# Startup rework of a raw Bass two-layer MLP with per-sample experts: PE and activation-table warm-up, a first weight chunk loaded and split in two halves, and a reordered closing stretch of layer 2

A Trainium2 kernel in raw Bass, reviewed for correctness before it was run.

## The reference

~~~python
import numpy as np
import jax
import jax.numpy as jnp
def _softmax(x, axis=-1):
    return jax.nn.softmax(x, axis=axis)
def _gelu(x):
    return jax.nn.gelu(x, approximate=True)
def _silu(x):
    return jax.nn.silu(x)
def _sigmoid(x):
    return jax.nn.sigmoid(x)
def _layernorm(x, axis=-1, eps=1e-05):
    m = jnp.mean(x, axis=axis, keepdims=True)
    v = jnp.var(x, axis=axis, keepdims=True)
    return (x - m) / jnp.sqrt(v + eps)
def _scatter_add(tgt, idx, src, axis=0):
    return tgt.at[idx].add(src)
def _segment_sum(src, seg, n):
    return jax.ops.segment_sum(src, seg, n)
kernel_name = 'mk_cond_resid_d1_seqx_r2_4b7b71'
def setup_inputs(seed: int=0):
    np.random.seed(seed)
    _w = jnp.asarray
    def _rec_inputs():
        import jax
        import jax.numpy as jnp
        _rk = jax.random.key(seed)
        x = -0.000125 + 0.9999 * jax.random.normal(jax.random.fold_in(_rk, 1), (16, 512, 512), jnp.float32)
        _lenS = 512 - jax.random.randint(jax.random.fold_in(_rk, 7), (16,), 0, max(1, 512 // 4) + 1, jnp.int32)
        _lenS2 = 512 - jax.random.randint(jax.random.fold_in(_rk, 8), (16,), 0, max(1, 512 // 4) + 1, jnp.int32)
        itok_B_0_7 = jax.random.randint(jax.random.fold_in(_rk, 11), (16,), 0, 8, jnp.int32)
        return (x, itok_B_0_7)
    x, itok_B_0_7 = _rec_inputs()
    def _L0_cond_setup():
        import jax, jax.numpy as jnp
        import numpy as np
        IN, HID, OUT, PART, E = (512, 2048, 512, 128, 8)
        B, N = (16, 1024)
        key = jax.random.key(seed)
        ks = jax.random.split(key, 8)
        s1 = 1.0 / np.sqrt(IN)
        s2 = 1.0 / np.sqrt(HID)
        return {'x': jax.random.normal(ks[0], (B, N, IN), dtype=jnp.float32), 'indices': jax.random.randint(ks[1], (B,), 0, E, dtype=jnp.int64), 'W1': jax.random.uniform(ks[2], (IN, HID), jnp.float32, -s1, s1), 'b1': jax.random.uniform(ks[3], (HID,), jnp.float32, -s1, s1), 'W2': jax.random.uniform(ks[4], (HID, OUT - PART), jnp.float32, -s2, s2), 'b2': jax.random.uniform(ks[5], (OUT - PART,), jnp.float32, -s2, s2), 'We': jax.random.uniform(ks[6], (E, HID, PART), jnp.float32, -s2, s2), 'be': jax.random.uniform(ks[7], (E, PART), jnp.float32, -s2, s2)}
    _L0_cond_all = _L0_cond_setup()
    _L0_cond_in = {k: v for k, v in _L0_cond_all.items() if k in ('W1', 'b1', 'W2', 'b2', 'We', 'be')}
    del _L0_cond_all
    return {'x': x, 'itok_B_0_7': itok_B_0_7, 'L0_cond_W1': _L0_cond_in['W1'], 'L0_cond_b1': _L0_cond_in['b1'], 'L0_cond_W2': _L0_cond_in['W2'], 'L0_cond_b2': _L0_cond_in['b2'], 'L0_cond_We': _L0_cond_in['We'], 'L0_cond_be': _L0_cond_in['be']}
def reference(x, itok_B_0_7, L0_cond_W1, L0_cond_b1, L0_cond_W2, L0_cond_b2, L0_cond_We, L0_cond_be):
    import jax
    import jax.numpy as jnp
    def _L0_cond_ref(x, indices, W1, b1, W2, b2, We, be):
        import jax, jax.numpy as jnp
        import numpy as np
        IN, HID, OUT, PART, E = (512, 2048, 512, 128, 8)
        B, N = (16, 1024)
        h = jax.nn.gelu(jnp.einsum('bni,ih->bnh', x, W1) + b1, approximate=False)
        shared_x = jnp.einsum('bnh,ho->bno', h, W2) + b2
        We_sel = We[indices]
        be_sel = be[indices]
        expert_x = jnp.einsum('bnh,bhp->bnp', h, We_sel) + be_sel[:, None, :]
        return jnp.concatenate([shared_x, expert_x], axis=-1)
    x = x + _L0_cond_ref(x, itok_B_0_7, L0_cond_W1, L0_cond_b1, L0_cond_W2, L0_cond_b2, L0_cond_We, L0_cond_be)
    return x
_drawn_inputs = setup_inputs
def setup_inputs(seed=0):
    import zlib
    import numpy as np
    out = dict(_drawn_inputs(seed))
    spreads = {}
    factors = {'L0_cond_b1': 6.363, 'L0_cond_b2': 4.872, 'L0_cond_be': 8.0}
    for name, (base, spread) in spreads.items():
        noise = np.random.default_rng([zlib.crc32(name.encode()), seed]).standard_normal(out[name].shape)
        drawn = base * np.exp(spread * noise) if base else spread * noise
        out[name] = jnp.asarray(drawn.astype(out[name].dtype))
    for name, factor in factors.items():
        out[name] = (out[name] * factor).astype(out[name].dtype)
    return out
~~~

## The kernel before

This version passed the check below.

~~~python
from contextlib import ExitStack
import concourse.bass as bass
from concourse import mybir
P = 128
B, N, IN, HID, OUT = 16, 512, 512, 2048, 512
PART, E = 128, 8
SHARED = OUT - PART
KC = IN // P
HT = HID // P
OT = OUT // P
ST = SHARED // P
WCOLS = IN + SHARED
W_RING = 4
H_BANKS = 4
HF_RING = 2
H_RING = 3
LAG = 2
EG = 4
GT = HT // EG
EARLY_W = W_RING + LAG + GT
F32 = mybir.dt.float32
F32R = mybir.dt.float32r
I32 = mybir.dt.int32
ALU = mybir.AluOpType
ACT = mybir.ActivationFunctionType
def build(nc, x, idx, w, we, b1, b2, be, out):
    with ExitStack() as ctx:
        def sb(name, shape, dt):
            return ctx.enter_context(nc.sbuf_tensor(name, shape, dt))
        def sem(name):
            return ctx.enter_context(nc.semaphore(name))
        w_hi = sb("w_hi", [P, HT, WCOLS], F32R)
        w_lo = sb("w_lo", [P, HT, WCOLS], F32R)
        e_hi = sb("e_hi", [P, EG, GT * PART], F32R)
        e_lo = sb("e_lo", [P, EG, GT * PART], F32R)
        w_raw = sb("w_raw", [P, W_RING, WCOLS], F32)
        e_raw = sb("e_raw", [P, EG, GT * PART], F32)
        x_raw = sb("x_raw", [P, 2, KC, N], F32)
        x_hi = sb("x_hi", [P, KC, N], F32R)
        x_lo = sb("x_lo", [P, KC, N], F32R)
        h_f32 = sb("h_f32", [P, HF_RING, N], F32)
        h_hi = sb("h_hi", [P, H_RING, N], F32R)
        h_lo = sb("h_lo", [P, H_RING, N], F32R)
        out_sb = sb("out_sb", [P, OT, N], F32)
        b1_sb = sb("b1_sb", [P, HT], F32)
        b2_sb = sb("b2_sb", [P, ST], F32)
        be_sb = sb("be_sb", [P, 2], F32)
        h_ps = ctx.enter_context(nc.psum_tensor("h_ps", [P, H_BANKS, N], F32))
        out_ps = ctx.enter_context(nc.psum_tensor("out_ps", [P, OT, N], F32))
        first_x_loaded = [sem(f"first_x_loaded{k}") for k in range(KC)]
        x_loaded = [sem("x_loaded_even"), sem("x_loaded_odd")]
        w_loaded = [sem(f"w_loaded{r}") for r in range(W_RING)]
        e_loaded = sem("e_loaded")
        biases_loaded = sem("biases_loaded")
        out_stored = [sem(f"out_stored{o}") for o in range(OT)]
        x_hi_done = sem("x_hi_done")
        x_lo_done = sem("x_lo_done")
        w_hi_done = sem("w_hi_done")
        w_lo_done = sem("w_lo_done")
        e_hi_done = sem("e_hi_done")
        e_lo_done = sem("e_lo_done")
        h_hi_done = sem("h_hi_done")
        h_lo_done = sem("h_lo_done")
        layer1_done = sem("layer1_done")
        layer2_done = sem("layer2_done")
        out_summed = sem("out_summed")
        out_ready = sem("out_ready")
        block = ctx.enter_context(nc.Block())
        def x_full(b, par):
            return 8 * b + 8 * par
        @block.sync
        def _(sp):
            def load_w(m):
                if m >= W_RING:
                    sp.wait_ge(w_lo_done, m - W_RING + 1)
                sp.dma_start(w_raw[:, m % W_RING, :], w[m]).then_inc(w_loaded[m % W_RING], 16)
            def load_x(b, par):
                sp.dma_start(x_raw[:, par], x[bass.ds(b, 1)].rearrange("a p k n -> (a p) k n")).then_inc(x_loaded[par], 16)
            def expert_of(b):
                return sp.value_load(idx[0:1, bass.ds(b, 1)], min_val=0, max_val=E - 1)
            def load_expert(e, par):
                sp.dma_start(e_raw[:, :, :],
                             we[bass.ds(e, 1)].rearrange("a p (g n) -> (a p) g n", g=EG)).then_inc(e_loaded, 16)
                sp.dma_start(be_sb[:, par:par + 1],
                             be[bass.ds(e, 1)].rearrange("a p n -> (a p) n")).then_inc(e_loaded, 16)
            def store(b):
                for o in range(OT):
                    sp.wait_ge(out_ready, OT * b + o + 1)
                    sp.dma_start(out[bass.ds(b, 1), o].rearrange("a p n -> (a p) n"),
                                 out_sb[:, o, :]).then_inc(out_stored[o], 16)
            sp.dma_start(x_raw[:, 0, 0], x[0, :, 0]).then_inc(first_x_loaded[0], 16)
            load_w(0)
            for k in range(1, KC):
                sp.dma_start(x_raw[:, 0, k], x[0, :, k]).then_inc(first_x_loaded[k], 16)
            sp.dma_start(b1_sb[:, :], b1).then_inc(biases_loaded, 16)
            load_w(1)
            load_expert(expert_of(0), 0)
            for m in range(2, W_RING):
                load_w(m)
            sp.dma_start(b2_sb[:, :], b2).then_inc(biases_loaded, 16)
            for m in range(W_RING, EARLY_W):
                load_w(m)
            e = expert_of(1)
            sp.wait_ge(e_lo_done, EG)
            load_expert(e, 1)
            for m in range(EARLY_W, HT):
                load_w(m)
            load_x(1, 1)
            store(0)
            with sp.Fori(0, B // 2 - 1) as pair:
                for par in (1, 0):
                    b = 2 * pair + 2 - par
                    sp.wait_ge(out_ready, OT * b)
                    load_x(b + 1, 1 - par)
                    e = expert_of(b + 1)
                    sp.wait_ge(e_lo_done, EG * b + EG)
                    load_expert(e, 1 - par)
                    store(b)
            store(B - 1)
            for o in range(OT):
                sp.wait_ge(out_stored[o], 16 * B)
        @block.scalar
        def _(act):
            def x_split(b, par, k):
                if isinstance(b, int) and b == 0:
                    act.wait_ge(first_x_loaded[k], 16)
                elif k == 0:
                    act.wait_ge(x_loaded[par], x_full(b, par))
                    act.wait_ge(layer1_done, HT * b)
                nc.scalar.activation(x_hi[:, k], x_raw[:, par, k], ACT.Copy).then_inc(x_hi_done, 1)
            def w_split(m):
                act.wait_ge(w_loaded[m % W_RING], 16 * (m // W_RING + 1))
                nc.scalar.activation(w_hi[:, m], w_raw[:, m % W_RING], ACT.Copy).then_inc(w_hi_done, 1)
            def e_split(b, g, first=False):
                act.wait_ge(e_loaded, 32 * b + 32)
                if not first:
                    if g < EG - 1:
                        act.wait_ge(layer2_done, (HT - 1) * (b - 1) + GT * (g + 1))
                    else:
                        act.wait_ge(out_summed, OT * b)
                nc.scalar.activation(e_hi[:, g], e_raw[:, g], ACT.Copy).then_inc(e_hi_done, 1)
            def gelu(b, m):
                act.wait_ge(layer1_done, HT * b + m + 1)
                if m >= HF_RING:
                    act.wait_ge(h_lo_done, HT * b + m - HF_RING + 1)
                if m >= H_RING:
                    act.wait_ge(layer2_done, (HT - 1) * b + m - H_RING + 1)
                bank, bias = h_ps[:, m % H_BANKS], b1_sb[:, m:m + 1]
                nc.scalar.activation(h_f32[:, m % HF_RING], bank, ACT.Gelu, bias=bias)
                nc.scalar.activation(h_hi[:, m % H_RING], bank, ACT.Gelu, bias=bias).then_inc(h_hi_done, 1)
            def batch(b, par, first=False, last=False):
                for m in range(HT):
                    gelu(b, m)
                    if first and m + LAG + 1 < HT:
                        w_split(m + LAG + 1)
                    if first and m in (1, 2):
                        e_split(b, m, first=True)
                    if m == 3:
                        e_split(b, EG - 1, first=first)
                    if m > 3 and m % GT == 3 and not last:
                        e_split(b + 1, m // GT - 1)
                if not last:
                    for k in range(KC):
                        x_split(b + 1, 1 - par, k)
            x_split(0, 0, 0)
            w_split(0)
            for k in range(1, KC):
                x_split(0, 0, k)
            w_split(1)
            e_split(0, 0, first=True)
            w_split(2)
            act.wait_ge(biases_loaded, 32)
            batch(0, 0, first=True)
            with act.Fori(0, B // 2 - 1) as pair:
                batch(2 * pair + 1, 1)
                batch(2 * pair + 2, 0)
            batch(B - 1, 1, last=True)
        @block.vector
        def _(dve):
            def x_split(b, par, k):
                dve.wait_ge(x_hi_done, KC * b + k + 1)
                nc.vector.tensor_tensor(x_lo[:, k], x_raw[:, par, k], x_hi[:, k].bitcast(F32),
                                        ALU.subtract).then_inc(x_lo_done, 1)
            def w_split(m):
                dve.wait_ge(w_hi_done, m + 1)
                nc.vector.tensor_tensor(w_lo[:, m], w_raw[:, m % W_RING], w_hi[:, m].bitcast(F32),
                                        ALU.subtract).then_inc(w_lo_done, 1)
            def e_split(b, g):
                dve.wait_ge(e_hi_done, EG * b + g + 1)
                nc.vector.tensor_tensor(e_lo[:, g], e_raw[:, g], e_hi[:, g].bitcast(F32),
                                        ALU.subtract).then_inc(e_lo_done, 1)
            def h_split(b, m):
                dve.wait_ge(h_hi_done, HT * b + m + 1)
                nc.vector.tensor_tensor(h_lo[:, m % H_RING], h_f32[:, m % HF_RING],
                                        h_hi[:, m % H_RING].bitcast(F32), ALU.subtract).then_inc(h_lo_done, 1)
            def finish(b, par, first=False):
                for o in range(OT):
                    dve.wait_ge(out_summed, OT * b + o + 1)
                    if not first:
                        dve.wait_ge(out_stored[o], 16 * b)
                    bias = b2_sb[:, o:o + 1] if o < ST else be_sb[:, par:par + 1]
                    nc.vector.scalar_tensor_tensor(out_sb[:, o], out_ps[:, o], bias, x_raw[:, par, o],
                                                   ALU.add, ALU.add).then_inc(out_ready, 1)
            def batch(b, par, first=False, last=False):
                for m in range(HT):
                    h_split(b, m)
                    if first and m + LAG + 1 < HT:
                        w_split(m + LAG + 1)
                    if first and m in (1, 2):
                        e_split(b, m)
                    if m == 3:
                        e_split(b, EG - 1)
                    if m > 3 and m % GT == 3 and not last:
                        e_split(b + 1, m // GT - 1)
                if not last:
                    for k in range(KC):
                        x_split(b + 1, 1 - par, k)
                finish(b, par, first)
            x_split(0, 0, 0)
            w_split(0)
            for k in range(1, KC):
                x_split(0, 0, k)
            w_split(1)
            e_split(0, 0)
            w_split(2)
            dve.wait_ge(biases_loaded, 32)
            batch(0, 0, first=True)
            with dve.Fori(0, B // 2 - 1) as pair:
                batch(2 * pair + 1, 1)
                batch(2 * pair + 2, 0)
            batch(B - 1, 1, last=True)
        @block.tensor
        def _(pe):
            def product(ps, hi, lo, v_hi, v_lo, start, stop):
                nc.tensor.matmul(ps, hi, v_hi, start=start, stop=False)
                nc.tensor.matmul(ps, hi, v_lo, start=False, stop=False)
                return nc.tensor.matmul(ps, lo, v_hi, start=False, stop=stop)
            def layer1(b, m, first):
                if first:
                    pe.wait_ge(w_lo_done, m + 1)
                if m >= H_BANKS:
                    pe.wait_ge(h_hi_done, HT * b + m - H_BANKS + 1)
                for k in range(KC):
                    if m == 0:
                        pe.wait_ge(x_lo_done, KC * b + k + 1)
                    c = slice(k * P, (k + 1) * P)
                    last = product(h_ps[:, m % H_BANKS], w_hi[:, m, c], w_lo[:, m, c],
                                   x_hi[:, k], x_lo[:, k], k == 0, k == KC - 1)
                last.then_inc(layer1_done, 1)
            def layer2(m, o):
                if o < ST:
                    hi, lo, c = w_hi[:, m], w_lo[:, m], slice(IN + o * P, IN + (o + 1) * P)
                else:
                    hi, lo, c = e_hi[:, m // GT], e_lo[:, m // GT], slice(m % GT * PART, (m % GT + 1) * PART)
                return product(out_ps[:, o], hi[:, c], lo[:, c], h_hi[:, m % H_RING], h_lo[:, m % H_RING],
                               m == 0, m == HT - 1)
            def layer2_inputs(b, m):
                pe.wait_ge(h_lo_done, HT * b + m + 1)
                if m % GT == 0:
                    pe.wait_ge(e_lo_done, EG * b + m // GT + 1)
            def batch(b, first=False):
                for m in range(HT):
                    layer1(b, m, first)
                    if m < LAG:
                        continue
                    layer2_inputs(b, m - LAG)
                    for o in range(OT):
                        if m == LAG and not first:
                            pe.wait_ge(out_ready, OT * (b - 1) + o + 1)
                        last = layer2(m - LAG, o)
                    last.then_inc(layer2_done, 1)
                layer2_inputs(b, HT - 2)
                for o in range(OT):
                    last = layer2(HT - 2, o)
                    if o == OT - 1:
                        last.then_inc(layer2_done, 1)
                    if o == 0:
                        layer2_inputs(b, HT - 1)
                    layer2(HT - 1, o).then_inc(out_summed, 1)
            batch(0, first=True)
            with pe.Fori(1, B) as b:
                batch(b)
def kernel(x, itok_B_0_7, L0_cond_W1, L0_cond_b1, L0_cond_W2, L0_cond_b2, L0_cond_We, L0_cond_be):
    import numpy as np
    import concourse.bacc as bacc
    from concourse.bass_utils import run_bass_kernel_spmd
    def rows(a, n):
        return np.asarray(a).reshape(n, P, -1)
    w1 = rows(L0_cond_W1, KC).reshape(KC, P, HT, P).transpose(2, 1, 0, 3).reshape(HT, P, IN)
    w2 = rows(L0_cond_W2, HT)
    arrays = {
        "x": np.asarray(x).reshape(B, N, KC, P).transpose(0, 3, 2, 1),
        "idx": np.asarray(itok_B_0_7).reshape(1, B),
        "w": np.concatenate([w1, w2], axis=2),
        "we": np.asarray(L0_cond_We).reshape(E, HT, P, PART).transpose(0, 2, 1, 3).reshape(E, P, HID),
        "b1": np.asarray(L0_cond_b1).reshape(HT, P).T,
        "b2": np.asarray(L0_cond_b2).reshape(ST, P).T,
        "be": np.asarray(L0_cond_be).reshape(E, P, 1),
    }
    arrays = {f"{k}_dram": np.ascontiguousarray(a) for k, a in arrays.items()}
    nc = bacc.Bacc("TRN2", target_bir_lowering=False, num_devices=1)
    args = [nc.dram_tensor(k, a.shape, mybir.dt.from_np(a.dtype), kind="ExternalInput").ap()
            for k, a in arrays.items()]
    out = nc.dram_tensor("out_dram", (B, OT, P, N), F32, kind="ExternalOutput").ap()
    build(nc, *args, out)
    got = run_bass_kernel_spmd(nc, [arrays], core_ids=[0]).results[0]["out_dram"]
    return got.transpose(0, 3, 1, 2).reshape(B, N, OUT)
~~~

## The change

The change shortens the kernel's cold start and the end of each batch. A zeroed bf16 tile feeds ten dummy matmuls, so that the PE clock is warm when real work arrives, and a one-column Gelu that brings in the activation table early. The first weight chunk is loaded and split as a W1 half and a W2 half, so layer 1 can begin once W1 alone is ready, and the `w_hi_done` and `w_lo_done` counts move up by one. At the end of each batch the last layer-2 step runs two output tiles behind the one before it, which gives the last `h` split time to finish while PE stays busy.

~~~diff
--- before.py
+++ after.py
@@ -14,14 +14,15 @@
 H_BANKS = 4
 HF_RING = 2
 H_RING = 3
 LAG = 2
+WARM = 10
 EG = 4
 GT = HT // EG
 EARLY_W = W_RING + LAG + GT
 F32 = mybir.dt.float32
 F32R = mybir.dt.float32r
-I32 = mybir.dt.int32
+BF16 = mybir.dt.bfloat16
 ALU = mybir.AluOpType
 ACT = mybir.ActivationFunctionType
 def build(nc, x, idx, w, we, b1, b2, be, out):
     with ExitStack() as ctx:
@@ -44,16 +45,19 @@
         out_sb = sb("out_sb", [P, OT, N], F32)
         b1_sb = sb("b1_sb", [P, HT], F32)
         b2_sb = sb("b2_sb", [P, ST], F32)
         be_sb = sb("be_sb", [P, 2], F32)
+        warm = sb("warm", [P, N], BF16)
         h_ps = ctx.enter_context(nc.psum_tensor("h_ps", [P, H_BANKS, N], F32))
         out_ps = ctx.enter_context(nc.psum_tensor("out_ps", [P, OT, N], F32))
         first_x_loaded = [sem(f"first_x_loaded{k}") for k in range(KC)]
         x_loaded = [sem("x_loaded_even"), sem("x_loaded_odd")]
         w_loaded = [sem(f"w_loaded{r}") for r in range(W_RING)]
+        first_w2_loaded = sem("first_w2_loaded")
         e_loaded = sem("e_loaded")
         biases_loaded = sem("biases_loaded")
         out_stored = [sem(f"out_stored{o}") for o in range(OT)]
+        warm_zeroed = sem("warm_zeroed")
         x_hi_done = sem("x_hi_done")
         x_lo_done = sem("x_lo_done")
         w_hi_done = sem("w_hi_done")
         w_lo_done = sem("w_lo_done")
@@ -71,9 +75,9 @@
         @block.sync
         def _(sp):
             def load_w(m):
                 if m >= W_RING:
-                    sp.wait_ge(w_lo_done, m - W_RING + 1)
+                    sp.wait_ge(w_lo_done, m - W_RING + 2)
                 sp.dma_start(w_raw[:, m % W_RING, :], w[m]).then_inc(w_loaded[m % W_RING], 16)
             def load_x(b, par):
                 sp.dma_start(x_raw[:, par], x[bass.ds(b, 1)].rearrange("a p k n -> (a p) k n")).then_inc(x_loaded[par], 16)
             def expert_of(b):
@@ -88,12 +92,13 @@
                     sp.wait_ge(out_ready, OT * b + o + 1)
                     sp.dma_start(out[bass.ds(b, 1), o].rearrange("a p n -> (a p) n"),
                                  out_sb[:, o, :]).then_inc(out_stored[o], 16)
             sp.dma_start(x_raw[:, 0, 0], x[0, :, 0]).then_inc(first_x_loaded[0], 16)
-            load_w(0)
+            sp.dma_start(w_raw[:, 0, :IN], w[0, :, :IN]).then_inc(w_loaded[0], 16)
             for k in range(1, KC):
                 sp.dma_start(x_raw[:, 0, k], x[0, :, k]).then_inc(first_x_loaded[k], 16)
             sp.dma_start(b1_sb[:, :], b1).then_inc(biases_loaded, 16)
+            sp.dma_start(w_raw[:, 0, IN:], w[0, :, IN:]).then_inc(first_w2_loaded, 16)
             load_w(1)
             load_expert(expert_of(0), 0)
             for m in range(2, W_RING):
                 load_w(m)
@@ -127,11 +132,14 @@
                 elif k == 0:
                     act.wait_ge(x_loaded[par], x_full(b, par))
                     act.wait_ge(layer1_done, HT * b)
                 nc.scalar.activation(x_hi[:, k], x_raw[:, par, k], ACT.Copy).then_inc(x_hi_done, 1)
-            def w_split(m):
-                act.wait_ge(w_loaded[m % W_RING], 16 * (m // W_RING + 1))
-                nc.scalar.activation(w_hi[:, m], w_raw[:, m % W_RING], ACT.Copy).then_inc(w_hi_done, 1)
+            def w_split(m, c=slice(0, WCOLS)):
+                if c.start:
+                    act.wait_ge(first_w2_loaded, 16)
+                else:
+                    act.wait_ge(w_loaded[m % W_RING], 16 * (m // W_RING + 1))
+                nc.scalar.activation(w_hi[:, m, c], w_raw[:, m % W_RING, c], ACT.Copy).then_inc(w_hi_done, 1)
             def e_split(b, g, first=False):
                 act.wait_ge(e_loaded, 32 * b + 32)
                 if not first:
                     if g < EG - 1:
@@ -161,12 +169,15 @@
                         e_split(b + 1, m // GT - 1)
                 if not last:
                     for k in range(KC):
                         x_split(b + 1, 1 - par, k)
+            act.wait_ge(warm_zeroed, 1)
+            nc.scalar.activation(warm[:, 0:1], warm[:, 1:2], ACT.Gelu)
             x_split(0, 0, 0)
-            w_split(0)
+            w_split(0, slice(0, IN))
             for k in range(1, KC):
                 x_split(0, 0, k)
+            w_split(0, slice(IN, WCOLS))
             w_split(1)
             e_split(0, 0, first=True)
             w_split(2)
             act.wait_ge(biases_loaded, 32)
@@ -180,11 +191,11 @@
             def x_split(b, par, k):
                 dve.wait_ge(x_hi_done, KC * b + k + 1)
                 nc.vector.tensor_tensor(x_lo[:, k], x_raw[:, par, k], x_hi[:, k].bitcast(F32),
                                         ALU.subtract).then_inc(x_lo_done, 1)
-            def w_split(m):
-                dve.wait_ge(w_hi_done, m + 1)
-                nc.vector.tensor_tensor(w_lo[:, m], w_raw[:, m % W_RING], w_hi[:, m].bitcast(F32),
+            def w_split(m, c=slice(0, WCOLS)):
+                dve.wait_ge(w_hi_done, 1 if c.stop == IN else m + 2)
+                nc.vector.tensor_tensor(w_lo[:, m, c], w_raw[:, m % W_RING, c], w_hi[:, m, c].bitcast(F32),
                                         ALU.subtract).then_inc(w_lo_done, 1)
             def e_split(b, g):
                 dve.wait_ge(e_hi_done, EG * b + g + 1)
                 nc.vector.tensor_tensor(e_lo[:, g], e_raw[:, g], e_hi[:, g].bitcast(F32),
@@ -215,12 +226,14 @@
                 if not last:
                     for k in range(KC):
                         x_split(b + 1, 1 - par, k)
                 finish(b, par, first)
+            nc.vector.memset(warm[:, :], 0.0).then_inc(warm_zeroed, 1)
             x_split(0, 0, 0)
-            w_split(0)
+            w_split(0, slice(0, IN))
             for k in range(1, KC):
                 x_split(0, 0, k)
+            w_split(0, slice(IN, WCOLS))
             w_split(1)
             e_split(0, 0)
             w_split(2)
             dve.wait_ge(biases_loaded, 32)
@@ -236,9 +249,9 @@
                 nc.tensor.matmul(ps, hi, v_lo, start=False, stop=False)
                 return nc.tensor.matmul(ps, lo, v_hi, start=False, stop=stop)
             def layer1(b, m, first):
                 if first:
-                    pe.wait_ge(w_lo_done, m + 1)
+                    pe.wait_ge(w_lo_done, m + 2 if m else 1)
                 if m >= H_BANKS:
                     pe.wait_ge(h_hi_done, HT * b + m - H_BANKS + 1)
                 for k in range(KC):
                     if m == 0:
@@ -269,15 +282,20 @@
                             pe.wait_ge(out_ready, OT * (b - 1) + o + 1)
                         last = layer2(m - LAG, o)
                     last.then_inc(layer2_done, 1)
                 layer2_inputs(b, HT - 2)
-                for o in range(OT):
-                    last = layer2(HT - 2, o)
-                    if o == OT - 1:
-                        last.then_inc(layer2_done, 1)
-                    if o == 0:
+                for o in range(OT + LAG):
+                    if o < OT:
+                        last = layer2(HT - 2, o)
+                        if o == OT - 1:
+                            last.then_inc(layer2_done, 1)
+                    if o == LAG:
                         layer2_inputs(b, HT - 1)
-                    layer2(HT - 1, o).then_inc(out_summed, 1)
+                    if o >= LAG:
+                        layer2(HT - 1, o - LAG).then_inc(out_summed, 1)
+            pe.wait_ge(warm_zeroed, 1)
+            for _ in range(WARM):
+                nc.tensor.matmul(h_ps[:, H_BANKS - 1], warm[:, :P], warm[:, :], start=True, stop=True)
             batch(0, first=True)
             with pe.Fori(1, B) as b:
                 batch(b)
 def kernel(x, itok_B_0_7, L0_cond_W1, L0_cond_b1, L0_cond_W2, L0_cond_b2, L0_cond_We, L0_cond_be):
~~~

## The check

The check is the build for the chip, then a run in the instruction-level simulator with its race detector on. The run must end, and the outputs must be finite and agree with the reference within bounds. The ways it can end:

A. it passes
B. a data race: two accesses to the same memory (SBUF, PSUM or DRAM) that nothing orders, a PSUM bank conflict among them
C. a semaphore race: a wait that different increments can meet, or an increment or clear that is not ordered with a wait and can change what the wait sees
D. deadlock or hang: instructions wait on each other for ever, whether the build finds the cycle, the simulator stops, or the run times out
E. NaN or inf turns up in an output or on the way
F. wrong values: finite, but they differ from the reference by more than the check allows
G. a read of memory that was never written or still holds another tile's data, or an access out of bounds
H. the build refuses the kernel: no space, an operand or instruction that the hardware rules do not allow, or a check of the builder such as low-precision accumulation
I. the chip stops the program with an error

## The review, before the run

**`warm` (new, SBUF, least trusted).** There are three users.
- DVE writes the whole tile: `nc.vector.memset(warm[:, :], 0.0).then_inc(warm_zeroed, 1)`.
- ACT waits `warm_zeroed >= 1`, then runs `nc.scalar.activation(warm[:, 0:1], warm[:, 1:2], ACT.Gelu)`. It reads column 1 and writes column 0.
- PE waits for the same `warm_zeroed >= 1`, then ten times runs `nc.tensor.matmul(h_ps[:, H_BANKS - 1], warm[:, :P], warm[:, :], ...)`. Column 0 is in both the stationary and the moving operand.

The memset is ordered before both users. Nothing orders the two users against each other. The Gelu carries no `then_inc`, and PE's first later wait on anything that follows it in ACT's stream is `w_lo_done >= 1` in `layer1(0, 0)`, after all ten warm-up matmuls. ACT waits for nothing from PE before the Gelu.

One semaphore value releases both, so an ACT write of `warm[:, 0]` is concurrent with PE reads of `warm[:, 0]`. The Trainium skill (architecture overview) says engines run in parallel and synchronise only through semaphores. Gelu(0) is 0, so the numbers would not change, but a race detector judges accesses and not values. A separate destination for the Gelu would have avoided the overlap.

**`h_ps` bank 3.** The warm-up matmuls write it with `start=True`. Layer 1 at `m = 3` restarts it on the same in-order engine. ACT reads it only after `layer1_done >= 4`. Safe.

**First chunk counts.** `w_hi_done` and `w_lo_done` go 1 (W1 half), 2 (W2 half), then `m + 2`.
- DVE waits `1 if c.stop == IN else m + 2`, which is 1, 2, 3 and so on. Correct.
- PE waits 1 for `m = 0` and `m + 2` after that. Its first use of the W2 half is `layer2(0, o)`, after `layer1(0, 2)` has waited for 4. Safe.
- `load_w(4)` waits `w_lo_done >= 2`, so both halves of slot 0 have been consumed before reuse. Later slots wait `m - 2`, which is the right chunk.
- `w_loaded[0]` gets 16 from the W1 half and reaches 32 with chunk 4. The W2 half has its own `first_w2_loaded`. No increments mix.

**Deadlock.** ACT and DVE issue the startup splits in the same order. SP issues x0, W1 half, x1 to x3, b1, W2 half and w1 with no wait that depends on later work. `warm_zeroed` comes from DVE's first instruction. No cycle.

**Closing stretch.** The order is (14,0), (14,1), (14,2), then the `h_lo` wait for 15, then (15,0), (14,3), (15,1), (15,2), (15,3).
- Each bank gets step 14 before step 15, and `stop` falls on 15.
- `out_summed` rises 4 per batch, in output order.
- `layer2_done` rises 14 + 1 = 15 = `HT - 1`, which matches the unchanged waits.
- The `h` split for 15 needs only `layer2_done >= 15b + 13`, so the earlier wait on `h_lo_done` cannot lock.
- DVE reads bank `o` after PE's last write there. The next batch waits `out_ready` before overwriting it.

**Space and dtypes.** SBUF comes to about 212,050 bytes per partition, against about 212,992 usable (208 KiB, by the Trainium skill's SBUF page). Tight, but it fits. PSUM is unchanged at 8 banks. A bf16 matmul into fp32 PSUM is legal, and the tile is fully initialised. The Gelu without an explicit bias is a new call form with a slight build risk.

**Numerics.** The real products and their operands are unchanged, as is the per-bank accumulation order.

The only unclosed place is the shared column 0 of `warm`.

Chances: A 8%, B 84%, C 2%, D 1%, E 0.5%, F 0.5%, G 1%, H 2.5%, I 0.5%.

Forecast: B.

## The result

The version failed with a data race.

~~~text
RaceCondition: Single-core race (core 0)
READ(warm) without proper synchronization with prior op WRITE(warm) which is Activation instruction #1, but this READ is only synchronized with Activation instructions through #0.
Prior Instruction I-297 : ACT Activation wait:S[warm_zeroed]>=1 out=[dt.bfloat16@warm_set:[[512, 128], [1, 1]]] in=[dt.bfloat16@warm_set+1:[[512, 128], [1, 1]], 0, 1, 0] func=ActivationFunctionType.Gelu 
Current Instruction I-1256 :  PE Matmult wait:S[warm_zeroed]>=1 out=[dt.float32@h_ps_set+1536:[[2048, 128], [1, 512]]] in=[dt.bfloat16@warm_set:[[512, 128], [1, 512]], dt.bfloat16@warm_set:[[512, 128], [1, 128]]] start_tensor_calc=True stop_tensor_calc=True tile_size=(128, 128) tile_position=(0, 0) 
~~~

## The repair

A later version passed the same check. Against the failing version:

~~~diff
--- before.py
+++ after.py
@@ -47,6 +47,7 @@
         b2_sb = sb("b2_sb", [P, ST], F32)
         be_sb = sb("be_sb", [P, 2], F32)
         warm = sb("warm", [P, N], BF16)
+        gelu_warm = sb("gelu_warm", [P, 1], F32)
         h_ps = ctx.enter_context(nc.psum_tensor("h_ps", [P, H_BANKS, N], F32))
         out_ps = ctx.enter_context(nc.psum_tensor("out_ps", [P, OT, N], F32))
         first_x_loaded = [sem(f"first_x_loaded{k}") for k in range(KC)]
@@ -171,7 +172,7 @@
                     for k in range(KC):
                         x_split(b + 1, 1 - par, k)
             act.wait_ge(warm_zeroed, 1)
-            nc.scalar.activation(warm[:, 0:1], warm[:, 1:2], ACT.Gelu)
+            nc.scalar.activation(gelu_warm[:, :], warm[:, 0:1], ACT.Gelu)
             x_split(0, 0, 0)
             w_split(0, slice(0, IN))
             for k in range(1, KC):
~~~

## Which parts matter

Each of these was run through the same check:

- only the part of the repair at lines 50 to 50 (from `h_ps = ctx.enter_context(nc.psum_tensor("h_ps", [P, H_BANKS, N], F32))`) of the failing version: failed with a data race, as before

## Why

The fault is that three engines use the tile `warm`, and one of the needed orderings, between ACT and PE, is missing.

- DVE writes all of it: `nc.vector.memset(warm[:, :], 0.0).then_inc(warm_zeroed, 1)`.
- ACT runs `act.wait_ge(warm_zeroed, 1)` and then `nc.scalar.activation(warm[:, 0:1], warm[:, 1:2], ACT.Gelu)`, which writes column 0.
- PE runs `pe.wait_ge(warm_zeroed, 1)` and then ten matmuls with operands `warm[:, :P]` and `warm[:, :]`. Both operands contain column 0.

The single increment from the memset releases ACT and PE together. The Gelu carries no `then_inc`, and before the warm-up matmuls no semaphore tells PE that the Gelu has finished. In the other direction, ACT waits for nothing from PE before the Gelu. PE's next wait is `pe.wait_ge(w_lo_done, m + 2 if m else 1)` in `layer1` at `m = 0`. That wait does follow the Gelu through ACT's later splits, but it stands after all the warm-up matmuls.

The tool message matches this. The prior instruction is the ACT Activation with `func=ActivationFunctionType.Gelu`, whose output is `dt.bfloat16@warm_set:[[512, 128], [1, 1]]`, one column at the start of `warm`. The current instruction is a PE Matmult whose inputs are `warm_set` with 512 and with 128 columns, so both cover that column. Its output `h_ps_set+1536` is bank 3, which at `3 * 512` elements is `h_ps[:, H_BANKS - 1]`. Both carry `wait:S[warm_zeroed]>=1`. The message names the write as Activation instruction #1 and says the read is synchronised only through #0. The code offers no wait before the warm-up matmuls that would carry PE past the Gelu.

The repair adds `gelu_warm = sb("gelu_warm", [P, 1], F32)` and changes the call to `nc.scalar.activation(gelu_warm[:, :], warm[:, 0:1], ACT.Gelu)`. The new destination is what removes the fault. ACT now only reads `warm`, PE only reads it, and the one writer, the memset, is ordered before both by `warm_zeroed`. `gelu_warm` has one writer and no reader. This is a cure and not a silencing of the check: the conflicting write to shared memory no longer exists.

The run of a part agrees. With the declaration alone the version failed with the same kind of race, because the Gelu still wrote `warm[:, 0:1]`. The changed call alone was not run, and could not be built, since it names a tile that the declaration creates. The two lines therefore form one repair.

Two details of the repair look incidental: the source moving from column 1 to column 0, and the F32 dtype of `gelu_warm`. Reading either column beside PE's reads is no conflict. Variants without these details were not run.

The alternative of keeping the destination in `warm`, with an increment on the Gelu and a matching PE wait, was not run. It would also delay the warm-up matmuls behind an activation whose purpose is to absorb a start-up cost.

The other parts of the change stayed in the repaired version, which passed: the split first chunk, the shifted `w_hi_done` and `w_lo_done` counts, and the reordered end of layer 2. None of them is part of this fault. Nothing printed shows whether the two warm-ups shorten the start.

## On a chip

The overlap is possible on a chip, since nothing there orders ACT against PE either, but by the code it should not change the outputs. The warm-up products go only to bank 3 of `h_ps`, and the first `layer1` matmul at `m = 3` has `start=True` over the whole bank, which by the Trainium skill's PSUM page overwrites the old data; the column also goes from zero to Gelu of zero. No chip run is shown.

## The review in hindsight

The review was right, and one step decided it: "Nothing orders the two users against each other." It listed the three users of `warm` with their exact column ranges. It then looked for a wait that could tie ACT to PE, and found that PE's first such wait is `w_lo_done >= 1`, "after all ten warm-up matmuls". The tool reported the same pair of instructions.

It also kept harmless values apart from ordered accesses: "Gelu(0) is 0, so the numbers would not change, but a race detector judges accesses and not values." That kept it from passing the line because the data stay zero. The remedy it named, a separate destination for the Gelu, is the repair that passed.

The places it closed as safe (the shifted counts, the closing order, the SBUF space) are all in the passing version. There is no real flaw in the deciding argument.

## What to carry to other kernels

When a scratch tile is added for warm-up or dummy work, list every engine that touches it and mark each access as a read or a write. One semaphore from the initialiser orders each user that waits on it after the initialisation, but does not order the users against each other. A result that nobody needs still needs a destination that no other engine reads or writes without an ordering, and an unordered write of an unchanged value is still reported as a race.
